# A change to a kernel

A Trainium2 kernel in raw Bass. Each change is traced through the code before it is run; then its result is given, and at the end why.

## The inputs

From the reference program:

~~~python
kernel_name = 'mk_adaln_attn_ffn_d1_seqx_r4_b869f1'
~~~

The reference program's inputs, by name, type and shape:

~~~text
x: float32 [32, 64, 256]
cond_256: float32 [32, 64]
L0_cond_rms_w: float32 [256]
L0_cond_wg_W: float32 [256, 8]
L0_cond_wg_b: float32 [8]
L0_cond_gg_W: float32 [64, 8]
L0_cond_gg_b: float32 [8]
L0_cond_W1: float32 [8, 256, 512]
L0_cond_b1: float32 [8, 512]
L0_cond_W2: float32 [8, 512, 512]
L0_cond_b2: float32 [8, 512]
L0_cond_W3: float32 [8, 512, 256]
L0_cond_b3: float32 [8, 256]
L0_attn_Wq: float32 [256, 1024]
L0_attn_bq: float32 [1024]
L0_attn_Wk: float32 [256, 1024]
L0_attn_bk: float32 [1024]
L0_attn_Wv: float32 [256, 1024]
L0_attn_bv: float32 [1024]
L0_attn_Wo: float32 [1024, 256]
L0_attn_bo: float32 [256]
L0_cond2_Wqkv: float32 [768, 256]
L0_cond2_bqkv: float32 [768]
L0_cond2_Wout: float32 [256, 256]
L0_cond2_bout: float32 [256]
L0_cond2_Wc1: float32 [256, 320]
L0_cond2_bc1: float32 [256]
L0_cond2_Wc2: float32 [16, 256]
L0_cond2_bc2: float32 [16]
L0_cond2_We1: float32 [256, 64]
L0_cond2_be1: float32 [256]
L0_cond2_We2: float32 [256, 256]
L0_cond2_be2: float32 [256]
L0_cond2_ln_g: float32 [256]
L0_cond2_ln_b: float32 [256]
L0_ffn_weight: float32 [256, 256]
L0_ffn_bias: float32 [256]
L0_ffn_delta_w: float32 [256, 8]
L0_ffn_delta_act: float32 [1]
~~~

## The kernel

This version passes the check below. Parts that the changes do not touch are left out, as marked.

~~~python
from contextlib import ExitStack
import numpy as np
import concourse.bass as bass
from concourse import mybir
F32 = mybir.dt.float32
BF16 = mybir.dt.bfloat16
I32 = mybir.dt.int32
ALU = mybir.AluOpType
ACT = mybir.ActivationFunctionType
X = mybir.AxisListType.X
P = 128
BATCH, SEQ, HID, COND = 32, 64, 256, 64
TOK = BATCH * SEQ
TT = TOK // P
KH = HID // P
EXP, MID, TOPK = 8, 512, 2
KM = MID // P
SLOT_TILES = (TOPK * TOK + EXP * (P - 1)) // P
H1, D1 = 16, 64
C1 = H1 * D1 // P
H2, D2 = 16, 16
C2 = H2 * D2 // P
PAIR = 2 * D2
HALF = H1 // 2
GATE_PAD = 32
BLK = 32
NBLK = HID // BLK
LN2 = float(np.log(2.0))
FI = 0.3 * 0.7
RMS_EPS, LN_EPS, MOD_EPS = 1e-6, 1e-5, 1e-8
TINY, FP4_MAX = 1e-30, 6.0
ROUND = 1.5 * 2.0 ** 22
NEG = -3.0e38
EXPONENT = 0x7F800000
COLS = dict(rms=KH, wg=KH * EXP, b1=EXP * KM, b2=EXP * KM, bq=C1, bk=C1, bq2=C2, bk2=2 * C2, wc2=KH * H2, pe=KH * SEQ)
ROWS = dict(bo=HID, bout=HID, bffn=HID, bc2=H2, delta=1)
HALF_ROWS = dict(bv=HALF * D1, bv2=HALF * D2)
SETUP_ROWS = dict(be2=HID, ln_g=HID, ln_b=HID)
AUG = dict(cond=BATCH, gg=EXP, wc1=HID, we1=HID)
AUG_K = COND + 2
def offsets(fields):
    out, at = {}, 0
    for name, width in fields.items():
        out[name] = (at, at + width)
        at += width
    return out, at
def l2_slot(g, odd, r):
    return 8 * (g % 2) + 4 * (g // 2) + 2 * odd + r
def exists(t, n):
    return not isinstance(t, int) or 0 <= t < n
def later(t):
    return not isinstance(t, int) or t > 0
class Steps:
    def __init__(self, engine, sem, base=0):
        self.engine, self.sem, self.base, self.n = engine, sem, base, 0
    def __call__(self, instruction):
        instruction.then_inc(self.sem, 1)
        self.n += 1
        self.engine.wait_ge(self.sem, self.base + self.n)
def build(nc, t_in, out):
    ctx = ExitStack()
    with ctx:
        sb = lambda name, shape, dt=F32: ctx.enter_context(nc.sbuf_tensor(name, shape, dt))
        sem = lambda name: ctx.enter_context(nc.semaphore(name))
        dram = lambda name, shape, dt: nc.dram_tensor(name, shape, dt, kind="Internal").ap()
        expert_out = dram("expert_out", (SLOT_TILES * P, HID), F32)
        arena = sb("arena", [P, EXP * 4096])
        L1_SIZE = KH * H1 * D1
        l1_weights = sb("l1_weights", [P, 4 * L1_SIZE])
        wq, wk, wv, wo = (l1_weights[:, n * L1_SIZE:(n + 1) * L1_SIZE].rearrange("p (k n) -> p k n", k=k)
                          for n, k in enumerate((KH, KH, KH, C1)))
        col_off, col_n = offsets(COLS)
        cols = sb("cols", [P, col_n])
        row_off, row_n = offsets(ROWS)
        rows = sb("rows", [P, row_n])
        half_off, half_n = offsets(HALF_ROWS)
        half_rows = sb("half_rows", [P, half_n])
        aug_off, aug_n = offsets(AUG)
        aug = sb("aug", [AUG_K, aug_n])
        b3 = sb("b3", [P, EXP * HID])
        field_t = sb("field_t", [P, TT, P])
        wffn = sb("wffn", [P, KH, HID])
        ident = sb("ident", [P, P])
        before = sb("before", [P, P], BF16)
        ones = sb("ones", [P, P], BF16)
        causal = sb("causal", [P, SEQ])
        weight_of = sb("weight_of", [P, TOPK, TT])
        slot_of = sb("slot_of", [P, TOPK, TT], I32)
        slot_tok = sb("slot_tok", [P, SLOT_TILES], I32)
        tile_expert = sb("tile_expert", [1, SLOT_TILES], I32)
        act_inv = sb("act_inv", [P, 2])
        maskb = sb("maskb", [P, TT * EXP], BF16)
        xg = sb("xg", [P, HID])
        xg_t = sb("xg_t", [P, KH, P])
        h1 = sb("h1", [P, MID])
        h1_t = sb("h1_t", [P, KM, P])
        h2 = sb("h2", [P, MID])
        h2_t = sb("h2_t", [P, KM, P])
        y = sb("y", [P, HID])
        col = lambda name: cols[:, col_off[name][0]:col_off[name][1]]
        row = lambda name: rows[:, row_off[name][0]:row_off[name][1]]
        half_row = lambda name: half_rows[:, half_off[name][0]:half_off[name][1]]
        part = lambda name, k: aug[0:k, aug_off[name][0]:aug_off[name][1]]
        W1_AT, W2_AT, W3_AT, E_SIZE = 0, KH * MID, KH * MID + KM * MID, 4096
        class Region:
            def __init__(self, buffer, at, end):
                self.buffer, self.at, self.end = buffer, at, end
            def __call__(self, *shape, parts=P):
                n = int(np.prod(shape))
                assert self.at + n <= self.end
                ap = self.buffer[0:parts, self.at:self.at + n]
                self.at += n
                if len(shape) == 2:
                    ap = ap.rearrange("p (a b) -> p a b", b=shape[1])
                if len(shape) == 3:
                    ap = ap.rearrange("p (a b c) -> p a b c", b=shape[1], c=shape[2])
                return ap
        SETUP_FROM = 3
        r = Region(arena, SETUP_FROM * E_SIZE, EXP * E_SIZE)
        x_t = r(KH, TOK)
        sq_t = r(KH, TOK)
# ... lines 122 to 162 left out
        srow = lambda name: setup_rows[0:BATCH, set_off[name][0]:set_off[name][1]]
        r = Region(arena, 0, EXP * E_SIZE)
        wq2, wk2, wv2 = r(KH, HID), r(KH, 2 * HID), r(KH, HID)
        wc1 = r(KH, HID)
# ... lines 167 to 186 left out
        ps = ctx.enter_context(nc.psum_tensor("ps", [P, 8, 512], F32))
# ... lines 188 to 211 left out
        fp_ps = sem("fp_ps")
        fvar_set = sem("fvar_set")
        froot_set = sem("froot_set")
        fp_set = sem("fp_set")
        ft_ps = sem("ft_ps")
        ft_set = sem("ft_set")
        falog_ps = sem("falog_ps")
        falog_set = sem("falog_set")
        faexp_set = sem("faexp_set")
        fa_set = sem("fa_set")
        fat_ps = sem("fat_ps")
        tanh_set = sem("tanh_set")
        pow_set = sem("pow_set")
        wq_set = sem("wq_set")
        wqt_ps = sem("wqt_ps")
        setup_done = sem("setup_done")
        arena_free = sem("arena_free")
        field_set = sem("field_set")
        x_gathered = sem("x_gathered")
        xt_ps = sem("xt_ps")
        xt_set = sem("xt_set")
        l1_ps = sem("l1_ps")
        h1_set = sem("h1_set")
        h1t_ps = sem("h1t_ps")
        h1t_set = sem("h1t_set")
        l2_ps = sem("l2_ps")
        h2_set = sem("h2_set")
        h2t_ps = sem("h2t_ps")
        h2t_set = sem("h2t_set")
        y_ps = sem("y_ps")
        y_set = sem("y_set")
        y_stored = sem("y_stored")
        l2w_loaded = sem("l2w_loaded")
        y_gathered = sem("y_gathered")
        x_tile = sem("x_tile")
        m_set = sem("m_set")
        mt_ps = sem("mt_ps")
# ... lines 249 to 287 left out
        xqt_set = sem("xqt_set")
        f_ps = sem("f_ps")
        fin_set = sem("fin_set")
        stored = sem("stored")
        cols_loaded = sem("cols_loaded")
        aug_loaded = sem("aug_loaded")
        b3_loaded = sem("b3_loaded")
        gatew_set = sem("gatew_set")
        squared = sem("squared")
        gatet_set = sem("gatet_set")
        gatetok_ps = sem("gatetok_ps")
        hot_set = sem("hot_set")
        ids_ps = sem("ids_ps")
        ids_set = sem("ids_set")
        a_set = sem("a_set")
        v2_zeroed = sem("v2_zeroed")
        block = ctx.enter_context(nc.Block())
        SMALL = 5
        SIDE_STEPS = 8
        @block.sync
        def _(sp):
            sp.dma_start(cols[:, :], t_in["cols"]).then_inc(cols_loaded, 16)
            sp.dma_start(x_t, t_in["x_t"].rearrange("(k p) n -> p k n", p=P)).then_inc(xt_loaded, 16)
            sp.dma_start(aug[:, :], t_in["aug"]).then_inc(aug_loaded, 16)
            sp.dma_start(rows[:, :], t_in["rows"].to_broadcast([P, row_n])).then_inc(small_loaded, 16)
            for half in range(2):
                sp.dma_start(half_rows[half * SEQ:(half + 1) * SEQ, :],
                             t_in["half_rows"][half:half + 1, :].to_broadcast([SEQ, half_n])).then_inc(small_loaded, 16)
            sp.dma_start(setup_rows, t_in["setup_rows"].to_broadcast([P, set_n])).then_inc(small_loaded, 16)
            sp.dma_start(we2, t_in["we2_t"].rearrange("(k p) n -> p k n", p=P)).then_inc(small_loaded, 16)
            sp.dma_start(w_raw, t_in["ffn_w"].rearrange("(k p) n -> p k n", p=P)).then_inc(ffn_loaded, 16)
            sp.dma_start(w_delta, t_in["ffn_dw"].rearrange("(k p) n -> p k n", p=P)).then_inc(ffn_loaded, 16)
            def expert(e):
                at = e * E_SIZE
                for name, off, k, n in (("w1", W1_AT, KH, MID), ("w2", W2_AT, KM, MID), ("w3", W3_AT, KM, HID)):
                    sp.dma_start(arena[:, at + off:at + off + k * n].rearrange("p (k n) -> p k n", n=n),
                                 t_in[name][e].rearrange("(k p) n -> p k n", p=P)).then_inc(moe_loaded, 16)
            for e in range(EXP):
                if e == 0:
                    expert(e)
                    sp.dma_start(b3[:, :], t_in["b3"].to_broadcast([P, EXP * HID])).then_inc(b3_loaded, 16)
                    continue
                sp.wait_ge(moe_loaded, 48 * e)
                if e == SETUP_FROM:
                    sp.wait_ge(arena_free, 1)
                expert(e)
            sp.wait_ge(setup_done, 1)
            for dst, name in ((wq, "wq"), (wk, "wk"), (wv, "wv"), (wo, "wo")):
                sp.dma_start(dst[:, :, :], t_in[name].rearrange("(k p) n -> p k n", p=P)).then_inc(w1_loaded, 16)
            sp.wait_ge(y_ps, SLOT_TILES)
            for dst, name in ((wq2, "wq2"), (wk2, "wk2"), (wv2, "wv2"), (wc1, "wc1"), (wout2, "wout2")):
                sp.dma_start(dst, t_in[name].rearrange("(k p) n -> p k n", p=P)).then_inc(l2w_loaded, 16)
            sp.dma_start(x_in, t_in["x"][0:P, :]).then_inc(x_tile, 16)
            with sp.Fori(0, TT - 1) as t:
                sp.wait_ge(x1_set, t + 1)
                sp.dma_start(x_in, t_in["x"][bass.ds((t + 1) * P, P), :]).then_inc(x_tile, 16)
                sp.wait_ge(fin_set, t + 1)
                sp.dma_start(out[bass.ds(t * P, P), :], fin).then_inc(stored, 16)
            sp.wait_ge(fin_set, TT)
            sp.dma_start(out[(TT - 1) * P:TT * P, :], fin).then_inc(stored, 16)
            sp.wait_ge(stored, 16 * (TT + 1))
        @block.gpsimd
        def _(pool):
            pool.memset(ident[:, :], 0.0).then_inc(ident_set, 1)
            pool.memset(causal[:, :], 1.0).then_inc(ident_set, 1)
            pool.memset(before[:, :], 1.0).then_inc(ident_set, 1)
            pool.memset(ones[:, :], 1.0).then_inc(consts_set, 1)
            for table, pattern, cm in ((iota_m8, [[0, TT], [1, EXP]], 0), (tile_start, [[P, SLOT_TILES]], 0),
                                       (iota_lo, [[1, P]], 0), (iota_hi, [[1, SLOT_TILES]], 0),
                                       (iota_row, [[0, TOPK], [1, TT]], 0), (iota_p, [[0, 1]], 1)):
                pool.iota(table, pattern=pattern, base=-EXP if table is iota_m8 else 0, channel_multiplier=cm,
                          allow_small_or_imprecise_dtypes=True).then_inc(consts_set, 1)
            pool.wait_ge(ident_set, 3)
            pool.affine_select(out=ident[:, :], in_=ident[:, :], compare_op=ALU.not_equal, fill=1.0, base=0,
                               pattern=[[-1, P]], channel_multiplier=1).then_inc(consts_set, 1)
            pool.affine_select(out=before[:, :], in_=before[:, :], compare_op=ALU.is_gt, fill=0.0, base=0,
                               pattern=[[1, P]], channel_multiplier=-1).then_inc(consts_set, 1)
            pool.wait_ge(consts_set, 9)
            for half in range(2):
                if half:
                    pool.wait_ge(mask_set, 1)
                part_ = causal[half * SEQ:(half + 1) * SEQ, :]
                pool.affine_select(out=part_, in_=part_, compare_op=ALU.is_ge, fill=0.0, base=0,
                                   pattern=[[-1, SEQ]], channel_multiplier=1).then_inc(mask_set, 1)
            pool.wait_ge(mask_set, 2)
            pool.wait_ge(ids_set, 1)
            for j in range(SLOT_TILES):
                if j:
                    pool.wait_ge(xt_ps, j)
                pool.indirect_dma_start(
                    out=xg[:, :], out_offset=None, in_=t_in["x"],
                    in_offset=bass.IndirectOffsetOnAxis(ap=slot_tok[:, j:j + 1], axis=0)).then_inc(x_gathered, 16)
            pool.wait_ge(y_ps, SLOT_TILES)
            pool.memset(v2, 0.0).then_inc(v2_zeroed, 1)
            pool.memset(fin, 0.0).then_inc(stored, 16)
            pool.wait_ge(y_stored, 16 * SLOT_TILES)
            for t in range(TT):
                if t:
                    pool.wait_ge(m_set, t)
                for c in range(TOPK):
                    pool.indirect_dma_start(
                        out=yg[:, c, :], out_offset=None, in_=expert_out,
                        in_offset=bass.IndirectOffsetOnAxis(ap=slot_of[:, c, t:t + 1], axis=0)).then_inc(y_gathered, 16)
        @block.tensor
        def _(pe):
            mm = pe.matmul
            pe.wait_ge(xt_loaded, 16)
            pe.wait_ge(gatew_set, 3)
            for k in range(KH):
                for g in range(4):
# ... lines 398 to 412 left out
            for b, src in ((2, gate_t), (3, cond_t)):
                for n in range(4):
                    last = pe.transpose(ps[:, b, n * P:(n + 1) * P], src[:, n * P:(n + 1) * P], ident[:, :])
            last.then_inc(gatetok_ps, 1)
            for k in range(KH):
                last = mm(ps[:, 4, k * BATCH:(k + 1) * BATCH], part("we1", COND + 1)[:, k * P:(k + 1) * P],
                          part("cond", COND + 1), start=True, stop=True)
            last.then_inc(fhid_ps, 1)
            pe.wait_ge(masks_set, 1)
            mm(bank(2, TT * EXP), before[:, :], maskb[:, :], start=True, stop=True)
            mm(bank(3, TT * EXP), ones[:, :], maskb[:, :], start=True, stop=True).then_inc(rank_ps, 1)
            pe.wait_ge(hot_set, 1)
            for n in range(TOPK * TT):
                last = mm(bank(0, 2 * SLOT_TILES), lo_hot[:, n, :], hi_ids[:, n, :, :], start=n == 0, stop=n == TOPK * TT - 1)
            last.then_inc(ids_ps, 1)
            pe.wait_ge(small_loaded, 16 * SMALL)
            pe.wait_ge(fhid_set, 1)
            for k in range(KH):
                last = mm(ps[0:BATCH, 7, 0:HID], f_hid[:, k, :], we2[:, k, :], start=k == 0, stop=k == KH - 1)
            last.then_inc(fp_ps, 1)
            pe.wait_ge(experts_set, 1)
            flat = arena[:, :]
            def turn_x(j):
                pe.wait_ge(x_gathered, 16 * (j + 1))
                for k in range(KH):
                    last = pe.transpose(ps[:, 5, k * P:(k + 1) * P], xg[:, k * P:(k + 1) * P], ident[:, :])
                last.then_inc(xt_ps, 1)
            def layer1(j):
                e = pe.value_load(tile_expert[0:1, bass.ds(j, 1)], min_val=0, max_val=EXP - 1)
                pe.wait_ge(moe_loaded, 48 * (e + 1))
                pe.wait_ge(xt_set, j + 1)
                at = e * E_SIZE + W1_AT
                for k in range(KH):
                    last = mm(bank(0), xg_t[:, k, :], flat[:, bass.ds(at + k * MID, MID)], start=k == 0, stop=k == KH - 1)
                last.then_inc(l1_ps, 1)
            def turn(src, b, ready, done, j):
                pe.wait_ge(ready, j + 1)
                for k in range(KM):
                    last = pe.transpose(ps[:, b, k * P:(k + 1) * P], src[:, k * P:(k + 1) * P], ident[:, :])
                last.then_inc(done, 1)
            def layer2(j):
                e = pe.value_load(tile_expert[0:1, bass.ds(j, 1)], min_val=0, max_val=EXP - 1)
                pe.wait_ge(h1t_set, j + 1)
                at = e * E_SIZE + W2_AT
                for k in range(KM):
                    last = mm(bank(2), h1_t[:, k, :], flat[:, bass.ds(at + k * MID, MID)], start=k == 0, stop=k == KM - 1)
                last.then_inc(l2_ps, 1)
            def layer3(j):
                e = pe.value_load(tile_expert[0:1, bass.ds(j, 1)], min_val=0, max_val=EXP - 1)
                pe.wait_ge(h2t_set, j + 1)
                if later(j):
                    pe.wait_ge(y_set, j)
                at = e * E_SIZE + W3_AT
                for k in range(KM):
                    last = mm(bank(4, HID), h2_t[:, k, :], flat[:, bass.ds(at + k * HID, HID)], start=k == 0, stop=k == KM - 1)
                last.then_inc(y_ps, 1)
            def expert_step(j):
                if exists(j, SLOT_TILES):
                    layer2(j)
                if exists(j - 1, SLOT_TILES):
                    layer3(j - 1)
                if exists(j, SLOT_TILES):
                    turn(h2, 3, h2_set, h2t_ps, j)
                if exists(j + 1, SLOT_TILES):
                    turn(h1, 1, h1_set, h1t_ps, j + 1)
                if exists(j + 2, SLOT_TILES):
                    layer1(j + 2)
                if exists(j + 3, SLOT_TILES):
                    turn_x(j + 3)
            def side_stage(j):
                if j == 1:
                    pe.wait_ge(fp_set, 1)
                    for k in range(KH):
                        last = pe.transpose(ps[:, 6, k * BATCH:(k + 1) * BATCH], f_a[:, k * P:(k + 1) * P],
                                            ident[0:BATCH, 0:BATCH])
                    last.then_inc(ft_ps, 1)
                if j == 2:
                    pe.wait_ge(ft_set, 1)
                    pe_tab = col("pe").rearrange("p (k n) -> p k n", k=KH)
                    for k in range(KH):
                        last = mm(ps[0:BATCH, 7, 0:SEQ], f_t[:, k, :], pe_tab[:, k, :], start=k == 0, stop=k == KH - 1)
                    last.then_inc(falog_ps, 1)
                if j in (4, 5):
                    pe.wait_ge(fa_set, 1)
                    if j == 5:
                        pe.wait_ge(field_set, 1)
                    for b in range(2):
                        at = ((j - 4) * 2 + b) * 8
                        last = mm(bank(6 + b), ones_f, field[:, at:at + 8, :], start=True, stop=True)
                    last.then_inc(fat_ps, 1)
                if j == 7:
                    pe.wait_ge(wq_set, 1)
                    pe.wait_ge(field_set, 2)
                    for o in range(KH):
                        for k in range(KH):
                            last = pe.transpose(ps[:, 6, k * HID + o * P:k * HID + (o + 1) * P],
                                                w_q[:, o, k * P:(k + 1) * P], ident[:, :])
                    last.then_inc(wqt_ps, 1)
            pe.wait_ge(ids_set, 1)
            for j in range(-3, SIDE_STEPS):
                expert_step(j)
                side_stage(j)
            with pe.Fori(SIDE_STEPS, SLOT_TILES - 3) as j:
                expert_step(j)
            for j in range(SLOT_TILES - 3, SLOT_TILES + 1):
                expert_step(j)
            pe.wait_ge(w1_loaded, 16 * 4)
            pe.wait_ge(y_set, SLOT_TILES)
            def halves():
                return [(s, slice(s * SEQ, (s + 1) * SEQ)) for s in range(2)]
            def take_wait(b):
                mm(ps[:, b, 0:1], ones[:, :], ones[:, 0:1], start=True, stop=True)
            def l1_turn_m(t):
                pe.wait_ge(m_set, t + 1)
                if later(t):
                    pe.wait_ge(exp1_set, 2 * t)
                for k in range(KH):
                    last = pe.transpose(ps[:, 0, k * P:(k + 1) * P], m_rows[:, k * P:(k + 1) * P], ident[:, :])
                last.then_inc(mt_ps, 1)
            def l1_q_or_k(t, wt):
                for n, b in enumerate((3, 0)):
                    if wt is wk:
                        pe.wait_ge(qk_set, 4 * t + n + 1)
                    elif n == 0:
                        pe.wait_ge(mt_set, t + 1)
                    for c in range(4):
                        f = (n * 4 + c) * P
                        for k in range(KH):
                            last = mm(ps[:, b, c * P:(c + 1) * P], wt[:, k, f:f + P], m_t[:, k, :],
                                      start=k == 0, stop=k == KH - 1)
                    last.then_inc(qk_ps, 1)
            def l1_v(t, s):
                pe.wait_ge(qk_set, 4 * t + 3 + s)
                for k in range(KH):
                    for r in range(2):
                        last = mm(ps[r * SEQ:(r + 1) * SEQ, (3, 0)[s], :], m_t[:, k, s * SEQ:(s + 1) * SEQ],
                                  wv[:, k, r * 512:(r + 1) * 512], start=k == 0, stop=k == KH - 1,
                                  tile_position=(0, r * SEQ))
                last.then_inc(v_ps, 1)
# ... lines 552 to 564 left out
            def turn_p(p, banks, done):
                for m in range(HALF):
                    last = pe.transpose(banks[m // 4][:, m % 4 * P:(m % 4 + 1) * P],
                                        p[:, 2 * m:2 * m + 2, :], ident[:, :])
                    if m % 4 == 3:
                        last.then_inc(done, 1)
            def l1_turn_p(t):
                pe.wait_ge(p1_set, t + 1)
                if later(t):
                    pe.wait_ge(ob_set, t)
                    pe.wait_ge(x1t_set, t)
                turn_p(p1, T1, pt1_ps)
            def l1_context(t):
# ... lines 578 to 580 left out
                for r in range(2):
                    rows_ = slice(r * SEQ, (r + 1) * SEQ)
                    for cm in range(4):
                        for s, q in halves():
                            for g in range(2):
                                at, h = cm * P + s * SEQ, 2 * cm + g
                                last = mm(ps[g * D1:(g + 1) * D1, 1 + r, at:at + SEQ], v[rows_, s, h * D1:(h + 1) * D1],
                                          pt1[rows_, 4 * g + cm, q], start=True, stop=True, tile_position=(r * SEQ, g * D1))
                    last.then_inc(ctx_ps, 1)
            def l1_out(t):
                pe.wait_ge(ctx_set, 2 * t + 2)
                for c in range(C1):
                    last = mm(bank(1, HID), ctx_t[:, c, :], wo[:, c, :], start=c == 0, stop=c == C1 - 1)
                last.then_inc(o_ps, 1)
            def l1_turn_x1(t):
                pe.wait_ge(x1_set, t + 1)
                for k in range(KH):
                    last = pe.transpose(ps[:, 2, k * P:(k + 1) * P], x1[:, k * P:(k + 1) * P], ident[:, :])
                last.then_inc(x1t_ps, 1)
            def l2_qk(t):
                pe.wait_ge(x1t_set, t + 1)
                for b, wt, chunks in ((4, wq2, C2), (5, wk2, 2 * C2)):
                    for c in range(chunks):
                        for k in range(KH):
                            last = mm(ps[:, b, c * P:(c + 1) * P], wt[:, k, c * P:(c + 1) * P], x1_t[:, k, :],
                                      start=k == 0, stop=k == KH - 1)
                    last.then_inc(qk2_ps, 1)
            def l2_hidden(t):
                if later(t):
                    pe.wait_ge(a_set, t)
                for c in range(KH):
                    dst = ps[:, 6, c * P:(c + 1) * P]
                    for k in range(KH):
                        mm(dst, wc1[:, k, c * P:(c + 1) * P], x1_t[:, k, :], start=k == 0, stop=False)
                    last = mm(dst, part("wc1", AUG_K)[:, c * P:(c + 1) * P],
                              part("cond", AUG_K)[:, bass.ds(2 * t, 2)].unsqueeze(2).to_broadcast([AUG_K, 2, SEQ]),
                              start=False, stop=True)
                last.then_inc(hc_ps, 1)
            def l2_coherence_v(t):
                pe.wait_ge(hc_set, t + 1)
                wc2 = col("wc2").rearrange("p (k n) -> p k n", k=KH)
                for k in range(KH):
                    mm(ps[:, 6, HID:HID + H2], hc_t[:, k, :], wc2[:, k, :], start=k == 0, stop=k == KH - 1)
                for s, q in halves():
                    for k in range(KH):
                        for r in range(2):
                            last = mm(ps[r * SEQ:(r + 1) * SEQ, 6, s * P:(s + 1) * P], x1_t[:, k, q],
                                      wv2[:, k, r * P:(r + 1) * P], start=k == 0, stop=k == KH - 1,
                                      tile_position=(0, r * SEQ))
                last.then_inc(v2_ps, 1)
# ... lines 631 to 647 left out
            def l2_turn_p(t):
                pe.wait_ge(p2_set, t + 1)
                pe.wait_ge(v2_set, t + 1)
                if later(t):
                    pe.wait_ge(fin_set, t)
                turn_p(p2, T2, pt2_ps)
            def l2_context(t):
                pe.wait_ge(pt2_set, 2 * t + 2)
                take_wait(4)
                for r in range(2):
                    rows_ = slice(r * SEQ, (r + 1) * SEQ)
                    for s, q in halves():
                        for odd in range(2):
                            for g in range(4):
                                last = mm(ps[g * PAIR:(g + 1) * PAIR, 4 + r, s * SEQ:(s + 1) * SEQ], v2[rows_, s, 2 * g + odd, :],
                                          pt2[rows_, l2_slot(g, odd, r) // 2, q], start=odd == 0, stop=odd == 1,
                                          tile_position=(r * SEQ, g * PAIR))
                last.then_inc(out2_ps, 1)
            def l2_out(t):
                pe.wait_ge(out2_set, t + 1)
                for c in range(C2):
                    last = mm(bank(6, HID), out2_t[:, c, :], wout2[:, c, :], start=c == 0, stop=c == C2 - 1)
                last.then_inc(a_ps, 1)
            def l2_turn_q(t):
                pe.wait_ge(xq_set, t + 1)
                for k in range(KH):
                    last = pe.transpose(ps[:, 7, k * P:(k + 1) * P], xq[:, k * P:(k + 1) * P], ident[:, :])
                last.then_inc(xqt_ps, 1)
            def l2_ffn(t):
                pe.wait_ge(xqt_set, t + 1)
                for k in range(KH):
                    last = mm(bank(7, HID), xq_t[:, k, :], wffn[:, k, :], start=k == 0, stop=k == KH - 1)
                last.then_inc(f_ps, 1)
# ... lines 681 to 723 left out
            token_step(1)
            with pe.Fori(2, TT - 1) as t:
                token_step(t)
            for t in range(TT - 1, TT + 2):
                token_step(t)
        @block.scalar
        def _(act):
# ... lines 731 to 752 left out
            def copy_x(j):
                act.wait_ge(xt_ps, j + 1)
                act.copy(xg_t[:, :, :], ps[:, 5, 0:KH * P].rearrange("p (k q) -> p k q", k=KH)).then_inc(xt_set, 1)
            def relu(dst, b, bias, ready, done, j):
                e = act.value_load(tile_expert[0:1, bass.ds(j, 1)], min_val=0, max_val=EXP - 1)
                act.wait_ge(ready, j + 1)
                at = col_off[bias][0]
                for k in range(KM):
                    last = f(dst[:, k, :], ps[:, b, k * P:(k + 1) * P], ACT.Relu, bias=cols[:, bass.ds(e * KM + at + k, 1)])
                last.then_inc(done, 1)
            def expert_step(j):
                if exists(j, SLOT_TILES):
                    relu(h2_t, 3, "b2", h2t_ps, h2t_set, j)
                if exists(j + 1, SLOT_TILES):
                    relu(h1_t, 1, "b1", h1t_ps, h1t_set, j + 1)
                if exists(j + 3, SLOT_TILES):
                    if exists(j + 2, SLOT_TILES) and (not isinstance(j, int) or j > -3):
                        act.wait_ge(l1_ps, j + 3)
                    copy_x(j + 3)
                if exists(j - 1, SLOT_TILES):
                    act.wait_ge(y_set, j)
                    act.dma_start(expert_out[bass.ds((j - 1) * P, P), :], y[:, :]).then_inc(y_stored, 16)
            def side_stage(j):
                if j == -1:
                    act.wait_ge(fvar_set, 1)
                    f(f_s[:, 3:4], f_s[:, 2:3], ACT.Sqrt).then_inc(froot_set, 1)
                if j == 2:
                    act.wait_ge(falog_set, 1)
                    f(fa, fa, ACT.Exp).then_inc(faexp_set, 1)
            for j in range(-3, SIDE_STEPS):
                expert_step(j)
                side_stage(j)
            with act.Fori(SIDE_STEPS, SLOT_TILES - 3) as j:
                expert_step(j)
            for j in range(SLOT_TILES - 3, SLOT_TILES + 1):
                expert_step(j)
            act.wait_ge(y_ps, SLOT_TILES)
            def l1_m(t):
                act.wait_ge(mt_ps, t + 1)
                act.copy(m_t, ps[:, 0, 0:KH * P].rearrange("p (k q) -> p k q", k=KH)).then_inc(mt_set, 1)
            def l1_q_or_k(t, dst, bias, at):
                for n in range(2):
                    act.wait_ge(qk_ps, 4 * t + at + n + 1)
                    for c in range(4):
                        cc = n * 4 + c
                        last = f(dst[:, cc, :], ps[:, (3, 0)[n], c * P:(c + 1) * P], ACT.Tanh, bias=col(bias)[:, cc:cc + 1])
                    last.then_inc(qk_set, 1)
            def l1_v(t):
                act.wait_ge(vb_set, 2 * t + 2)
                f(v, v, ACT.Tanh).then_inc(v_set, 1)
            def l1_exp(t):
                act.wait_ge(s1_ps, t + 1)
                for n in range(2):
                    f(e1[:, 8 * n:8 * n + 8, :], heads(S1[n]), ACT.Exp, scale=D1 ** -0.5).then_inc(exp1_set, 1)
            def l1_pt(t):
                for n in range(2):
                    act.wait_ge(pt1_ps, 2 * t + n + 1)
                    act.copy(pt1[:, 4 * n:4 * n + 4, :], T1[n].rearrange("p (m q) -> p m q", m=4)).then_inc(pt1_set, 1)
            def l1_tanh_o(t):
                act.wait_ge(ob_set, t + 1)
                f(o_rows, o_rows, ACT.Tanh).then_inc(o_set, 1)
            def l1_x1t(t):
                act.wait_ge(x1t_ps, t + 1)
                act.copy(x1_t, ps[:, 2, 0:KH * P].rearrange("p (k q) -> p k q", k=KH)).then_inc(x1t_set, 1)
            def l2_qk(t):
                for n, (dst, b, bias) in enumerate(((q2_t, 4, "bq2"), (k2_t, 5, "bk2"))):
                    act.wait_ge(qk2_ps, 2 * t + n + 1)
                    for c in range(dst.shape[1]):
                        last = f(dst[:, c, :], ps[:, b, c * P:(c + 1) * P], ACT.Identity, bias=col(bias)[:, c:c + 1])
                    last.then_inc(qk2_set, 1)
            def l2_hc(t):
                act.wait_ge(hc_ps, t + 1)
                f(hc_t, ps[:, 6, 0:KH * P].rearrange("p (k q) -> p k q", k=KH), ACT.Tanh).then_inc(hc_set, 1)
            def l2_ez(t):
                act.wait_ge(z_set, t + 1)
                f(ez, zc, ACT.Exp, scale=-1.0).then_inc(ez_set, 1)
            def l2_exp(t):
                for n in range(2):
                    act.wait_ge(u2_set, 2 * t + n + 1)
                    h = slice(8 * n, 8 * n + 8)
                    f(u2[:, h, :], u2[:, h, :], ACT.Exp, scale=D2 ** -0.5).then_inc(exp2_set, 1)
            def l2_out2(t):
                act.wait_ge(out2_ps, t + 1)
                act.copy(out2_t, ps[:, 4:4 + C2, 0:P]).then_inc(out2_set, 1)
            def l2_xqt(t):
                act.wait_ge(xqt_ps, t + 1)
                act.copy(xq_t, ps[:, 7, 0:KH * P].rearrange("p (k q) -> p k q", k=KH)).then_inc(xqt_set, 1)
# ... lines 840 to 868 left out
            for t in range(-1, 2):
                token_step(t)
            with act.Fori(2, TT - 1) as t:
                token_step(t)
            for t in range(TT - 1, TT + 2):
                token_step(t)
        @block.vector
        def _(dve):
            tt, ts, stt, red = dve.tensor_tensor, dve.tensor_scalar, dve.scalar_tensor_tensor, dve.tensor_reduce
            bc = lambda ap, n: ap.unsqueeze(2).to_broadcast([ap.shape[0], ap.shape[1], n])
            step = Steps(dve, dve_step)
            def quantise(step, x, q, tmp, mag, amax, scale, inv, mult, mult_inv, blocks):
                xb = lambda ap: ap.rearrange("p (b k) -> p b k", k=BLK)
                step(red(amax, xb(x), X, ALU.max, apply_absolute_value=True))
                step(ts(amax, amax, TINY, None, ALU.max))
                step(ts(scale.bitcast(I32), amax.bitcast(I32), EXPONENT, None, ALU.bitwise_and))
                if mult_inv is None:
                    step(stt(scale, scale, 0.25, mult, ALU.mult, ALU.mult))
                else:
# ... lines 888 to 890 left out
                step(ts(tmp, tmp, FP4_MAX, -FP4_MAX, ALU.min, ALU.max))
                step(ts(mag.bitcast(I32), tmp.bitcast(I32), EXPONENT, None, ALU.bitwise_and))
                step(ts(mag, mag, 1.0, ROUND, ALU.max, ALU.mult))
                step(tt(tmp, tmp, mag, ALU.add))
# ... lines 895 to 908 left out
            by_tile = lambda b: ps[:, b, :].rearrange("p (n g e) -> p g n e", n=4, g=4)
            quad = lambda ap: ap.rearrange("p (g n) -> p g n", n=4)
            step(ts(quad(var), by_tile(2)[:, :, :, EXP], 1.0 / HID, RMS_EPS, ALU.mult, ALU.add))
            dve.tensor_copy(newton, var).then_inc(var_set, 1)
# ... lines 913 to 937 left out
            step(red(count, tot[:, :, 0:TT], X, ALU.add))
            step(ts(pad_i, count, float(P - 1), None, ALU.add))
            step(ts(pad_i, pad_i, -P, None, ALU.bitwise_and))
            step(tt(pad_f, pad_i, count, ALU.subtract))
            step(dve.tensor_copy(tot[:, :, TT:TT + 1], pad_f.unsqueeze(2)))
            step(dve.memset(scan_zero, 0.0))
            fl = lambda ap: ap.rearrange("p e i -> p (e i)")
            step(dve.tensor_tensor_scan(fl(incl), fl(tot), fl(scan_zero), 0.0, ALU.add, ALU.add))
            step(tt(excl, incl, tot, ALU.subtract))
# ... lines 947 to 950 left out
            step(dve.tensor_copy(slot_of[:, :, :], slot_f))
            step(ts(slot_lo, slot_of[:, :, :], P - 1, None, ALU.bitwise_and))
            step(ts(slot_hi, slot_of[:, :, :], 7, None, ALU.logical_shift_right))
            flat2 = lambda ap: ap.rearrange("p c i -> p (c i)")
            step(dve.tensor_copy(lo_f, flat2(slot_lo)))
            step(dve.tensor_copy(hi_f, flat2(slot_hi)))
            N = TOPK * TT
            step(tt(hi_hot, bc(hi_f, SLOT_TILES), iota_hi.unsqueeze(1).to_broadcast([P, N, SLOT_TILES]), ALU.is_equal))
            step(ts(hi_ids[:, :, 0, :], hi_hot, iota_p, None, ALU.mult))
            step(tt(hi_ids[:, :, 1, :], hi_hot, bc(flat2(iota_row), SLOT_TILES), ALU.mult))
            tt(lo_hot, bc(lo_f, P), iota_lo.unsqueeze(1).to_broadcast([P, N, P]), ALU.is_equal).then_inc(hot_set, 1)
            step(tt(ends_le[0:1], incl[0:1, :, TT:TT + 1].rearrange("p e o -> p o e").to_broadcast([1, SLOT_TILES, EXP]),
                    bc(tile_start[0:1, :], EXP), ALU.is_le))
            step(red(expert_f[0:1, :], ends_le[0:1], X, ALU.add))
            ts(tile_expert[:, :], expert_f[0:1, :], float(EXP - 1), None, ALU.min).then_inc(experts_set, 1)
            dve.wait_ge(ids_ps, 1)
            step(dve.tensor_copy(ids_f, bank(0, 2 * SLOT_TILES).rearrange("p (h j) -> p h j", h=2)))
            stt(slot_tok[:, :], ids_f[:, 1, :], float(P), ids_f[:, 0, :], ALU.mult, ALU.add).then_inc(ids_set, 1)
            dve.wait_ge(expo_set, 2)
            step(red(gate_sum, expo, X, ALU.add))
# ... lines 971 to 975 left out
            def copy_out(dst, b, ready, done, j):
                dve.wait_ge(ready, j + 1)
                dve.tensor_copy(dst[:, :], bank(b)).then_inc(done, 1)
            def add_b3(j):
                e = dve.value_load(tile_expert[0:1, bass.ds(j, 1)], min_val=0, max_val=EXP - 1)
                dve.wait_ge(y_ps, j + 1)
                if later(j):
                    dve.wait_ge(y_stored, 16 * j)
                tt(y[:, :], bank(4, HID), b3[:, bass.ds(e * HID, HID)], ALU.add).then_inc(y_set, 1)
            def expert_step(j):
                if exists(j, SLOT_TILES):
                    copy_out(h2, 2, l2_ps, h2_set, j)
                if exists(j - 1, SLOT_TILES):
                    add_b3(j - 1)
                if exists(j + 2, SLOT_TILES):
                    copy_out(h1, 0, l1_ps, h1_set, j + 2)
            def side_stage(j):
                if j == -1:
                    dve.wait_ge(small_loaded, 16 * SMALL)
                    dve.wait_ge(fp_ps, 1)
                    step(tt(f_a, ps[0:BATCH, 7, 0:HID], srow("be2"), ALU.add))
                    step(red(f_s[:, 0:1], f_a, X, ALU.add))
                    step(ts(f_s[:, 0:1], f_s[:, 0:1], 1.0 / HID, None, ALU.mult))
                    step(ts(f_a, f_a, f_s[:, 0:1], None, ALU.subtract))
                    step(tt(f_b, f_a, f_a, ALU.mult))
                    step(red(f_s[:, 1:2], f_b, X, ALU.add))
                    ts(f_s[:, 2:3], f_s[:, 1:2], 1.0 / HID, LN_EPS, ALU.mult, ALU.add).then_inc(fvar_set, 1)
                if j == 0:
                    dve.wait_ge(froot_set, 1)
                    dve.wait_ge(fvar_set, 1)
                    step(dve.reciprocal(f_s[:, 3:4], f_s[:, 3:4]))
                    step(tt(f_s[:, 4:5], f_s[:, 2:3], f_s[:, 3:4], ALU.mult))
                    step(tt(f_s[:, 4:5], f_s[:, 4:5], f_s[:, 3:4], ALU.mult))
                    step(ts(f_s[:, 4:5], f_s[:, 4:5], -0.5, 1.5, ALU.mult, ALU.add))
                    step(tt(f_s[:, 3:4], f_s[:, 3:4], f_s[:, 4:5], ALU.mult))
                    step(ts(f_a, f_a, f_s[:, 3:4], None, ALU.mult))
                    step(tt(f_a, f_a, srow("ln_g"), ALU.mult))
                    tt(f_a, f_a, srow("ln_b"), ALU.add).then_inc(fp_set, 1)
                if j == 1:
                    dve.wait_ge(ft_ps, 1)
                    dve.tensor_copy(f_t, ps[:, 6, 0:KH * BATCH].rearrange("p (k b) -> p k b", k=KH)).then_inc(ft_set, 1)
                if j == 2:
                    dve.wait_ge(falog_ps, 1)
                    step(red(fa_max[:, 0:1], ps[0:BATCH, 7, 0:SEQ], X, ALU.max))
                    ts(fa, ps[0:BATCH, 7, 0:SEQ], fa_max[:, 0:1], None, ALU.subtract).then_inc(falog_set, 1)
                if j == 3:
                    dve.wait_ge(faexp_set, 1)
                    step(red(fa_max[:, 1:2], fa, X, ALU.add))
                    step(dve.reciprocal(fa_max[:, 2:3], fa_max[:, 1:2]))
                    step(ts(fa, fa, fa_max[:, 2:3], FI, ALU.mult, ALU.mult))
                    step(dve.memset(ones_f, 1.0))
                    tt(field, fa.unsqueeze(1).to_broadcast([BATCH, BATCH, SEQ]), bc(ident[0:BATCH, 0:BATCH], SEQ), ALU.mult
                       ).then_inc(fa_set, 1)
                if j in (4, 5):
                    dve.wait_ge(fat_ps, j - 3)
                    at = (j - 4) * 2 * 4
                    dve.tensor_copy(field_t[:, at:at + 8, :], ps[:, 6:8, :].rearrange("p b (i q) -> p (b i) q", q=P)
                                    ).then_inc(field_set, 1)
                if j == 6:
                    dve.wait_ge(ffn_loaded, 32)
                    dve.wait_ge(pow_set, 2)
                    step(dve.tensor_copy(w_delta, w_scale))
                    two = lambda ap: ap.rearrange("p k n -> p (k n)")
                    quantise(step, two(w_raw), two(w_q), two(w_tmp), two(w_mag), two(w_amax), two(w_scale), two(w_inv),
                             two(w_delta), None, KH * NBLK).then_inc(wq_set, 1)
                if j == 7:
                    dve.wait_ge(wqt_ps, 1)
                    dve.wait_ge(pow_set, 3)
                    dve.tensor_copy(wffn[:, :, :], ps[:, 6, :].rearrange("p (k o) -> p k o", k=KH)).then_inc(setup_done, 1)
            dve.wait_ge(b3_loaded, 16)
            dve.wait_ge(mask_set, 2)
            for j in range(-2, SIDE_STEPS):
                expert_step(j)
                side_stage(j)
            with dve.Fori(SIDE_STEPS, SLOT_TILES - 3) as j:
                expert_step(j)
            for j in range(SLOT_TILES - 3, SLOT_TILES + 1):
                expert_step(j)
            LOOP_STEPS = 26
            def l1_mix(t, step):
                dve.wait_ge(y_gathered, 16 * TOPK * (t + 1))
                step(ts(m_rows, yg[:, 0, :], weight_of[:, 0, bass.ds(t, 1)], None, ALU.mult))
                stt(m_rows, yg[:, 1, :], weight_of[:, 1, bass.ds(t, 1)], m_rows, ALU.mult, ALU.add).then_inc(m_set, 1)
            def l1_v(t, step):
                for s, b in enumerate((3, 0)):
                    dve.wait_ge(v_ps, 2 * t + s + 1)
                    tt(v[:, s, :], bank(b), half_row("bv"), ALU.add).then_inc(vb_set, 1)
            def l1_softmax(t, step):
                for n in range(2):
                    dve.wait_ge(exp1_set, 2 * t + n + 1)
                    h = slice(8 * n, 8 * n + 8)
                    step(tt(e1[:, h, :], e1[:, h, :], causal[:, :].unsqueeze(1).to_broadcast([P, 8, SEQ]), ALU.mult))
                step(red(z1, e1, X, ALU.add))
                step(dve.reciprocal(r1, z1))
                tt(p1, e1, bc(r1, SEQ), ALU.mult).then_inc(p1_set, 1)
            def l1_ctx(t, step):
                for n in range(2):
                    dve.wait_ge(ctx_ps, 2 * t + n + 1)
                    dve.tensor_copy(ctx_t[:, 4 * n:4 * n + 4, :], ps[:, 1 + n, :].rearrange("p (c q) -> p c q", c=4)
                                    ).then_inc(ctx_set, 1)
            def l1_bias_o(t, step):
                dve.wait_ge(o_ps, t + 1)
                tt(o_rows, bank(1, HID), row("bo"), ALU.add).then_inc(ob_set, 1)
            def l1_residual(t, step):
                dve.wait_ge(o_set, t + 1)
                dve.wait_ge(x_tile, 16 * (t + 1))
                if later(t):
                    dve.wait_ge(x1t_ps, t)
                tt(x1, x_in, o_rows, ALU.add).then_inc(x1_set, 1)
            def l2_z_v(t, step):
                dve.wait_ge(v2_ps, t + 1)
                tt(zc, ps[:, 6, HID:HID + H2], row("bc2"), ALU.add).then_inc(z_set, 1)
                for s in range(2):
                    dst = v2[:, s, :, :].rearrange("p (g o) (w d) -> p g (o w) d", o=2, w=2)[:, :, 0::3, :]
                    src = lambda ap: ap.rearrange("p (g o d) -> p g o d", o=2, d=D2)
                    last = tt(dst, src(ps[:, 6, s * P:(s + 1) * P]), src(half_row("bv2")), ALU.add)
                    if s == 0:
# ... lines 1093 to 1097 left out
            def l2_shift(t, step):
                dve.wait_ge(s2_ps, t + 1)
                for n in range(2):
                    step(red(mx2[:, 8 * n:8 * n + 8], heads(S2[n]), X, ALU.max))
                for n in range(2):
                    h = slice(8 * n, 8 * n + 8)
                    tt(u2[:, h, :], heads(S2[n]), bc(mx2[:, h], SEQ), ALU.subtract).then_inc(u2_set, 1)
            def l2_softmax(t, step):
                dve.wait_ge(ez_set, t + 1)
                step(ts(coh, ez, 1.0, None, ALU.add))
                step(dve.reciprocal(coh, coh))
                dve.wait_ge(exp2_set, 2 * t + 2)
                step(red(z2, u2, X, ALU.add))
                step(stt(r2, coh, MOD_EPS, z2, ALU.add, ALU.mult))
                step(dve.reciprocal(r2, r2))
                step(stt(r2, coh, 1.0 - FI, r2, ALU.mult, ALU.mult))
                tt(p2, u2, bc(r2, SEQ), ALU.mult).then_inc(p2_set, 1)
            def l2_field(t, step):
                share = field_t[:, bass.ds(t, 1), :].to_broadcast([P, 4, P])
                for n in range(2):
                    dve.wait_ge(pt2_ps, 2 * t + n + 1)
                    tt(pt2[:, 4 * n:4 * n + 4, :], T2[n].rearrange("p (m q) -> p m q", m=4), share, ALU.add
                       ).then_inc(pt2_set, 1)
            def l2_quantise(t, step):
                dve.wait_ge(a_ps, t + 1)
                tt(a_rows, bank(6, HID), row("bout"), ALU.add).then_inc(a_set, 1)
                dve.wait_ge(a_set, t + 1)
                quantise(step, a_rows, xq, q_tmp, q_mag, q_amax, q_scale, q_inv, act_inv[:, 0:1], act_inv[:, 1:2], NBLK
                         ).then_inc(xq_set, 1)
            def l2_result(t, step):
                dve.wait_ge(f_ps, t + 1)
                dve.wait_ge(stored, 16 * (t + 1))
                tt(fin, bank(7, HID), x1_bias, ALU.add).then_inc(fin_set, 1)
# ... lines 1131 to 1156 left out
            token_step(1, step)
            with dve.Fori(2, TT - 1) as t:
                inner = Steps(dve, dve_step, step.n + LOOP_STEPS * (t - 2))
                token_step(t, inner)
# ... lines 1161 to 1164 left out
def kernel(x, cond_256, L0_cond_rms_w, L0_cond_wg_W, L0_cond_wg_b, L0_cond_gg_W, L0_cond_gg_b, L0_cond_W1, L0_cond_b1,
# ... lines 1166 to 1168 left out
           L0_cond2_ln_g, L0_cond2_ln_b, L0_ffn_weight, L0_ffn_bias, L0_ffn_delta_w, L0_ffn_delta_act):
    import concourse.bacc as bacc
    from concourse.bass_utils import run_bass_kernel_spmd
    a = np.asarray
# ... lines 1173 to 1179 left out
    inv = np.float32(10000.0) ** np.repeat(np.arange(0, HID, 2, dtype=np.float32) / np.float32(HID), 2)
    pe = np.sin(pos[:, None] / inv[None, :]).astype(np.float32)
    wqkv = a(L0_cond2_Wqkv).reshape(3, HID, HID)
    bqkv = a(L0_cond2_bqkv).reshape(3, HID)
    def split_pairs(m):
        heads = a(m).reshape(-1, H2 // 2, 2, D2)
        parts = [np.zeros_like(heads), np.zeros_like(heads)]
        for odd in range(2):
            parts[odd][:, :, odd] = heads[:, :, odd]
        return np.concatenate([v.reshape(-1, HID) for v in parts], axis=1)
    cols = dict(
        rms=chunks(L0_cond_rms_w, KH), wg=krows(L0_cond_wg_W, KH),
# ... lines 1192 to 1202 left out
    aug = dict(
        cond=np.concatenate([a(cond_256).T, one, one]),
        gg=np.concatenate([a(L0_cond_gg_W), a(L0_cond_wg_b)[None], a(L0_cond_gg_b)[None]]),
        wc1=np.pad(np.concatenate([wc1[:, HID:].T, a(L0_cond2_bc1)[None]]), ((0, 1), (0, 0))),
        we1=np.pad(np.concatenate([a(L0_cond2_We1).T, a(L0_cond2_be1)[None]]), ((0, 1), (0, 0))))
# ... lines 1208 to 1219 left out
    t_in = {name: nc.dram_tensor(f"in_{name}", v.shape, mybir.dt.from_np(v.dtype), kind="ExternalInput").ap()
            for name, v in arrays.items()}
    out = nc.dram_tensor("out", (TOK, HID), F32, kind="ExternalOutput").ap()
# ... lines 1223 to 1226 left out
~~~

## The check

Each version is built for the chip and then run in the instruction-level simulator with its race detector on. The run must end, and the outputs must be finite and agree with the reference within bounds. A version can fail by a data race, a semaphore race, a deadlock, NaN or inf, wrong values, a read of memory that it has not written, or a refusal by the build. The simulator fills memory that was never written with NaN and refuses most reads of bytes that still belong to an earlier tile. The race detector takes semaphore waits and drains, with what follows from them, as order. Queue order serves between TensorE's matmuls and transposes, except in the row-tile case below; on another engine it does not order a compute instruction's write after an earlier compute instruction's read, whatever the distance. It also counts as data races, when nothing orders them, two engines on one PSUM bank and 32-partition quadrant, reads included; two matmuls from different row tiles of one tiling mode into one bank and quadrant; and two Pool instructions in which different Q7 cores both read or both write the same 16 partitions, the cores being counted from each operand's start partition. A wait on an engine's compute instruction covers its earlier compute instructions. Most reads of SBUF or PSUM bytes last written under another tensor's name are refused, padding included.

## Change 1, to the kernel above

~~~diff
--- before.py
+++ after.py
@@ -28,6 +28,7 @@
 LN2 = float(np.log(2.0))
 FI = 0.3 * 0.7
 RMS_EPS, LN_EPS, MOD_EPS = 1e-6, 1e-5, 1e-8
+XG = 4
 TINY, FP4_MAX = 1e-30, 6.0
 ROUND = 1.5 * 2.0 ** 22
 NEG = -3.0e38
@@ -90,7 +91,7 @@
         tile_expert = sb("tile_expert", [1, SLOT_TILES], I32)
         act_inv = sb("act_inv", [P, 2])
         maskb = sb("maskb", [P, TT * EXP], BF16)
-        xg = sb("xg", [P, HID])
+        xg = [sb(f"xg{n}", [P, HID]) for n in range(XG)]
         xg_t = sb("xg_t", [P, KH, P])
         h1 = sb("h1", [P, MID])
         h1_t = sb("h1_t", [P, KM, P])
@@ -227,7 +228,7 @@
         setup_done = sem("setup_done")
         arena_free = sem("arena_free")
         field_set = sem("field_set")
-        x_gathered = sem("x_gathered")
+        x_gathered = [sem(f"x_gathered{n}") for n in range(XG)]
         xt_ps = sem("xt_ps")
         xt_set = sem("xt_set")
         l1_ps = sem("l1_ps")
@@ -303,7 +304,6 @@
         v2_zeroed = sem("v2_zeroed")
         block = ctx.enter_context(nc.Block())
         SMALL = 5
-        SIDE_STEPS = 8
         @block.sync
         def _(sp):
             sp.dma_start(cols[:, :], t_in["cols"]).then_inc(cols_loaded, 16)
@@ -372,11 +372,11 @@
             pool.wait_ge(mask_set, 2)
             pool.wait_ge(ids_set, 1)
             for j in range(SLOT_TILES):
-                if j:
-                    pool.wait_ge(xt_ps, j)
+                if j >= XG:
+                    pool.wait_ge(xt_ps, j - XG + 1)
                 pool.indirect_dma_start(
-                    out=xg[:, :], out_offset=None, in_=t_in["x"],
-                    in_offset=bass.IndirectOffsetOnAxis(ap=slot_tok[:, j:j + 1], axis=0)).then_inc(x_gathered, 16)
+                    out=xg[j % XG][:, :], out_offset=None, in_=t_in["x"],
+                    in_offset=bass.IndirectOffsetOnAxis(ap=slot_tok[:, j:j + 1], axis=0)).then_inc(x_gathered[j % XG], 16)
             pool.wait_ge(y_ps, SLOT_TILES)
             pool.memset(v2, 0.0).then_inc(v2_zeroed, 1)
             pool.memset(fin, 0.0).then_inc(stored, 16)
@@ -433,15 +433,15 @@
             pe.wait_ge(experts_set, 1)
             flat = arena[:, :]
             def turn_x(j):
-                pe.wait_ge(x_gathered, 16 * (j + 1))
+                pe.wait_ge(x_gathered[j % XG], 16 * (j // XG + 1))
                 for k in range(KH):
-                    last = pe.transpose(ps[:, 5, k * P:(k + 1) * P], xg[:, k * P:(k + 1) * P], ident[:, :])
+                    last = pe.transpose(ps[:, 5, k * P:(k + 1) * P], xg[j % XG][:, k * P:(k + 1) * P], ident[:, :])
                 last.then_inc(xt_ps, 1)
             def layer1(j):
                 e = pe.value_load(tile_expert[0:1, bass.ds(j, 1)], min_val=0, max_val=EXP - 1)
+                at = pe.snap(e * E_SIZE + W1_AT)
                 pe.wait_ge(moe_loaded, 48 * (e + 1))
                 pe.wait_ge(xt_set, j + 1)
-                at = e * E_SIZE + W1_AT
                 for k in range(KH):
                     last = mm(bank(0), xg_t[:, k, :], flat[:, bass.ds(at + k * MID, MID)], start=k == 0, stop=k == KH - 1)
                 last.then_inc(l1_ps, 1)
@@ -452,17 +452,17 @@
                 last.then_inc(done, 1)
             def layer2(j):
                 e = pe.value_load(tile_expert[0:1, bass.ds(j, 1)], min_val=0, max_val=EXP - 1)
+                at = pe.snap(e * E_SIZE + W2_AT)
                 pe.wait_ge(h1t_set, j + 1)
-                at = e * E_SIZE + W2_AT
                 for k in range(KM):
                     last = mm(bank(2), h1_t[:, k, :], flat[:, bass.ds(at + k * MID, MID)], start=k == 0, stop=k == KM - 1)
                 last.then_inc(l2_ps, 1)
             def layer3(j):
                 e = pe.value_load(tile_expert[0:1, bass.ds(j, 1)], min_val=0, max_val=EXP - 1)
+                at = pe.snap(e * E_SIZE + W3_AT)
                 pe.wait_ge(h2t_set, j + 1)
                 if later(j):
                     pe.wait_ge(y_set, j)
-                at = e * E_SIZE + W3_AT
                 for k in range(KM):
                     last = mm(bank(4, HID), h2_t[:, k, :], flat[:, bass.ds(at + k * HID, HID)], start=k == 0, stop=k == KM - 1)
                 last.then_inc(y_ps, 1)
@@ -509,13 +509,9 @@
                                                 w_q[:, o, k * P:(k + 1) * P], ident[:, :])
                     last.then_inc(wqt_ps, 1)
             pe.wait_ge(ids_set, 1)
-            for j in range(-3, SIDE_STEPS):
+            for j in range(-3, SLOT_TILES + 1):
                 expert_step(j)
                 side_stage(j)
-            with pe.Fori(SIDE_STEPS, SLOT_TILES - 3) as j:
-                expert_step(j)
-            for j in range(SLOT_TILES - 3, SLOT_TILES + 1):
-                expert_step(j)
             pe.wait_ge(w1_loaded, 16 * 4)
             pe.wait_ge(y_set, SLOT_TILES)
             def halves():
@@ -779,13 +775,9 @@
                 if j == 2:
                     act.wait_ge(falog_set, 1)
                     f(fa, fa, ACT.Exp).then_inc(faexp_set, 1)
-            for j in range(-3, SIDE_STEPS):
+            for j in range(-3, SLOT_TILES + 1):
                 expert_step(j)
                 side_stage(j)
-            with act.Fori(SIDE_STEPS, SLOT_TILES - 3) as j:
-                expert_step(j)
-            for j in range(SLOT_TILES - 3, SLOT_TILES + 1):
-                expert_step(j)
             act.wait_ge(y_ps, SLOT_TILES)
             def l1_m(t):
                 act.wait_ge(mt_ps, t + 1)
@@ -1044,13 +1036,9 @@
                     dve.tensor_copy(wffn[:, :, :], ps[:, 6, :].rearrange("p (k o) -> p k o", k=KH)).then_inc(setup_done, 1)
             dve.wait_ge(b3_loaded, 16)
             dve.wait_ge(mask_set, 2)
-            for j in range(-2, SIDE_STEPS):
+            for j in range(-2, SLOT_TILES + 1):
                 expert_step(j)
                 side_stage(j)
-            with dve.Fori(SIDE_STEPS, SLOT_TILES - 3) as j:
-                expert_step(j)
-            for j in range(SLOT_TILES - 3, SLOT_TILES + 1):
-                expert_step(j)
             LOOP_STEPS = 26
             def l1_mix(t, step):
                 dve.wait_ge(y_gathered, 16 * TOPK * (t + 1))
~~~

### Trace

1. The diff, hunk by hunk.
   - `XG = 4` is a new constant.
   - `xg` goes from one `[P, HID]` F32 tensor to a list `xg0`..`xg3`.
   - `x_gathered` becomes a list of four semaphores.
   - `SIDE_STEPS` is deleted.
   - The Pool gather loop waits `xt_ps >= j - XG + 1` from j = 4, writes `xg[j % XG]` and increments `x_gathered[j % XG]` by 16.
   - `turn_x` waits on that slot's semaphore and reads that slot into bank 5.
   - `layer1`, `layer2` and `layer3` snap `at` before their waits.
   - PE, ACT and DVE replace a static head, a `Fori` and a static tail with one unrolled `range`.

2. The constants. `SLOT_TILES` = (2*2048 + 8*127)//128 = 5112//128 = 39. The old schedule was -3..7 static, 8..35 in `Fori`, then 36..39 static. The new range -3..39 is the same sequence. On DVE it starts at -2, as before.

3. Does any `exists` or `later` test now give another answer? For j in 8..35, a loop value answered true everywhere. As an integer, j - 1 >= 7 and j + 3 <= 38, so each test is true, and `later(j)` is true. The ACT condition `j > -3` is true as well. `side_stage(j)` runs for j up to 39 but has branches only for j in -1..7, so it emits nothing more. The `Steps` count of DVE gains nothing, and `inner`, based on `step.n`, keeps its value. No compute, wait or DMA instruction is added or lost in that range.

4. Why unrolling is needed: `j % XG` selects a Python list element, which a loop register could not do. With every loop that calls `turn_x` unrolled, j runs 0..38 as an integer there. Pool's loop was already static.

5. Slot reuse, first trips. Gathers 0..3 write slots 0..3 with no `xt_ps` wait, but after `pool.wait_ge(ids_set, 1)`, which is when `slot_tok` is complete. The slots are four separate tensors, so there is no earlier accessor. Gather 4 waits `xt_ps >= 1`, meaning `turn_x(0)` has completed both its transposes out of `xg0`, since the increment is on the last one and matmuls complete in order. Gather 4 then writes `xg0`.

6. Middle and last trips. Gather 20 waits `xt_ps >= 17`, so `turn_x(16)`, the last reader of slot 0, is over. Gather 38 waits `xt_ps >= 35`, so `turn_x(34)` is over; 34 % 4 = 2 and 38 % 4 = 2. No write meets a pending read.

7. Read side. `turn_x(0)` waits `x_gathered[0] >= 16`; `turn_x(5)` waits `x_gathered[1] >= 32`; `turn_x(38)` waits `x_gathered[2] >= 160`. Slot 2 serves j = 2, 6, ..., 38, ten gathers, 160 in all. The final value is met exactly.

8. Four gathers can now be in flight together. Could partial completions of one fill the count of another? The Trainium skill's "DMA: Bandwidth & Descriptors" warns that two DMAs in flight on one semaphore can pass a wait early. Here each slot has its own semaphore, and gather j + 4 is not issued until `xt_ps >= j + 1`. That implies PE passed its wait for 16 * (j//4 + 1) on this semaphore. So at most one DMA is outstanding per semaphore, and each increment is ordered after the wait before it. The semaphore race closes there. Two gathers into one slot are ordered by the same chain.

9. Deadlock question: gather j needs `turn_x(j - 4)`, which needs only gather j - 4 and earlier PE work. PE's step -3 does `turn_x(0)`, step -2 does `layer1(0)` and `turn_x(1)`. `layer1(0)` waits `xt_set >= 1`, which ACT's step -3 `copy_x(0)` gives. The new Pool wait is weaker than the old `xt_ps >= j`, so it adds no edge to any cycle.

10. Bank 5 and `xg_t` now that gathers run ahead. `turn_x(j+3)` rewrites bank 5 after `layer1(j+2)` on PE, which waited `xt_set >= j + 3`, so `copy_x(j+2)` has read the bank. ACT's `copy_x(j+3)` waits `l1_ps >= j + 3`, so `layer1(j+2)` has finished with `xg_t`. For j = -2 that is `l1_ps >= 1` before `copy_x(1)`. These orders never depended on the gather being late.

11. Did the late gather order anything else? After the loop Pool waits `y_ps >= 39` before `memset(v2)` and `memset(fin)`, and `y_stored >= 624` before gathering `expert_out`. Those waits remain. `y_ps` 39 also implies every `turn_x`, hence every x gather, is finished.

12. The snapped `at`. In `layer1`, `value_load` comes after `experts_set`, and the snap computes e * 4096 + 0, at most 28672; the last read ends at 28672 + 512 + 512 = 29696. `layer3` has offset 2*512 + 4*512 = 3072, so at most 31744, and reaches 31744 + 3*256 + 256 = 32768, exactly the arena's end. `tile_expert` is not rewritten on printed lines, so moving the arithmetic before the semaphore waits changes no value. `snap` is the prescribed way to turn a register into a value, and each call makes its own. Whether its bounds carry through the expression, and how many registers stay live, is builder behaviour not settled by printed lines; the old unrolled steps already produced many such loads, and each value dies within its layer.

13. Space, since the sum is near the limit. arena 131072, l1_weights 32768, cols 264*4 = 1056, rows 785*4 = 3140, half_rows 2560, aug 2208, b3 8192, field_t 8192, wffn 2048, ident 512, before, ones and causal 768, weight_of and slot_of 256, slot_tok and tile_expert 312, act_inv 8, maskb 256, xg 1024, xg_t 1024, h1, h1_t, h2 and h2_t 8192, y 1024: total 204612. Three more slots add 3072, giving 207684 against about 208 KiB, leaving about 5,100. Any tensor in the omitted lines would count too; the printed regions sit inside arena, so the growth appears to fit.

14. Semaphores: three more. The printed ones are far below 256, though part of the list is left out. Partly left-out `token_step`, `quantise`, `l1_context`, `l1_scores`, `l2_scores` and `l2_z_v` are outside the edited phase.

15. Weighing. The riskiest new access is gather j into `xg[j % 4]` while PE may still transpose from it; `pool.wait_ge(xt_ps, j - XG + 1)` closes it, and the per-slot semaphore closes the counting. What remains is builder doubt over space and registers. The forecast is a pass.

Verdict before the run: it passes the check (chance of passing: 88 in 100).

### Result

The version passed the check. It also gave the right result on a Trainium2 chip.

## Why change 1 passed

A near version failed with a semaphore race:

~~~text
SemaphoreRace: PE (I-507) waits for semaphore $137 x_gathered >= 16, which can be met by Pool (I-160) (incremented it to 16) and also by Pool (I-169) (incremented it to 64): on hardware the wait may pass after either.
~~~

From that version to this one:

~~~diff
--- before.py
+++ after.py
@@ -229,5 +229,5 @@
         arena_free = sem("arena_free")
         field_set = sem("field_set")
-        x_gathered = sem("x_gathered")
+        x_gathered = [sem(f"x_gathered{n}") for n in range(XG)]
         xt_ps = sem("xt_ps")
         xt_set = sem("xt_set")
@@ -305,5 +305,4 @@
         block = ctx.enter_context(nc.Block())
         SMALL = 5
-        SIDE_STEPS = 8
         @block.sync
         def _(sp):
@@ -378,5 +377,5 @@
                 pool.indirect_dma_start(
                     out=xg[j % XG][:, :], out_offset=None, in_=t_in["x"],
-                    in_offset=bass.IndirectOffsetOnAxis(ap=slot_tok[:, j:j + 1], axis=0)).then_inc(x_gathered, 16)
+                    in_offset=bass.IndirectOffsetOnAxis(ap=slot_tok[:, j:j + 1], axis=0)).then_inc(x_gathered[j % XG], 16)
             pool.wait_ge(y_ps, SLOT_TILES)
             pool.memset(v2, 0.0).then_inc(v2_zeroed, 1)
@@ -435,5 +434,5 @@
             flat = arena[:, :]
             def turn_x(j):
-                pe.wait_ge(x_gathered, 16 * (j + 1))
+                pe.wait_ge(x_gathered[j % XG], 16 * (j // XG + 1))
                 for k in range(KH):
                     last = pe.transpose(ps[:, 5, k * P:(k + 1) * P], xg[j % XG][:, k * P:(k + 1) * P], ident[:, :])
~~~

The easiest place to break is the start of the gather loop. With `if j >= XG:`, Pool issues gathers 0 to 3 with no wait between them, so four can be in flight.

In the near version all four increment one `x_gathered`. The message says PE's wait for 16 can be met by I-160, which brings it to 16, and also by I-169, which brings it to 64. Those are likely gathers 0 and 3. The rule that a wait must not be satisfiable by an increment it did not count, when that increment is ordered neither after the wait nor after the increments it counted, is what the message applies. The DMA page gives the hardware reason: the engines finish independently, so a later DMA's partial increments can fill the count before an earlier one has landed.

In this version `.then_inc(x_gathered[j % XG], 16)` pairs with `pe.wait_ge(x_gathered[j % XG], 16 * (j // XG + 1))`. Gather 4 reuses slot 0 only after `pool.wait_ge(xt_ps, j - XG + 1)`, here 1. That means `turn_x(0)` has passed its wait for 16 and finished reading `xg0`. Each semaphore therefore has one DMA outstanding. Gather 38 waits for 35, which covers `turn_x(34)`, the previous user of slot 2, and its reader waits for 160 after ten gathers. The same wait also protects the buffer itself.

The trace in hindsight. The forecast was right. Step 8 decided it: one semaphore per slot, and at most one DMA outstanding on each, the very point on which the near version failed. Steps 5 to 7 supply the recounted values: 1, 17 and 35 on `xt_ps`, and 16, 32 and 160 on the slot semaphores. One remark in step 14 is false: `quantise` is not outside the edited phase, since `side_stage(6)` on DVE calls it inside the unrolled range. It ran at that same step before the change, so the forecast does not suffer. Step 12 left the bounds of the snap and the live registers open, and steps 13 and 14 left space and semaphore totals open because of omitted lines; the build and both runs settle that this version fits. The totals 204612 and 207684 bytes recount correctly for the printed tensors.

To carry over. When one gather buffer becomes several and the DMAs are allowed to run ahead, check that each in-flight slot that is waited for on its own has its own semaphore, and that a slot's next DMA waits for something that implies the reader has passed its wait on the previous one and finished reading the slot.
